# A change to a kernel

A Trainium2 kernel in raw Bass. Each change is traced through the code before it is run; then its result is given, and at the end why.

## The inputs

From the reference program:

~~~python
kernel_name = 'mk_flamingo_gated_d1_seqx_r8_4ade9b'
~~~

The reference program's inputs, by name, type and shape:

~~~text
x: float32 [64, 128, 128]
ctx_768: float32 [64, 77, 96]
mask_BxS2_bf1: bool [64, 77]
g_xattn: float32 [1]
g_ffn: float32 [1]
L0_xattn_Wq: float32 [128, 128]
L0_xattn_Wk: float32 [96, 128]
L0_xattn_Wv: float32 [96, 128]
L0_xattn_Wo: float32 [128, 128]
L0_ffn_Wg: float32 [128, 8]
L0_ffn_W11: float32 [8, 128, 256]
L0_ffn_W12: float32 [8, 128, 256]
L0_ffn_W2: float32 [8, 256, 128]
~~~

## The kernel

This version passes the check below. Parts that the changes do not touch are left out, as marked.

~~~python
from contextlib import ExitStack
import concourse.bass as bass
from concourse import mybir
P = 128
ALU = mybir.AluOpType
ACT = mybir.ActivationFunctionType
F32 = mybir.dt.float32
F32R = mybir.dt.float32r
BF16 = mybir.dt.bfloat16
U8 = mybir.dt.uint8
AX_X = mybir.AxisListType.X
HEADS = 16
TOPK = 2
U32 = mybir.dt.uint32
I32 = mybir.dt.int32
HD = 8
GROUPS = 4
HPG = HEADS // GROUPS
KA = 64
UNROLL = 4
LN_EPS = 1e-5
GATE_EPS = 1e-8
HIGH = 0xFFFFF000
MASKED = 3.3895313892515355e38
def flamingo_block(nc, x, ctx_in, mask, g_xattn, g_ffn, wq, wk, wv, wo, wg, w11, w12, w2, out):
    NB, T, D = x.shape
    C = ctx_in.shape[1]
    M = mask.shape[1]
    E, _, I = w11.shape
    KB = M - KA
    HPC = 8
    RB = HPC * KB
    NC_A = HEADS // 2
    NC_B = HEADS // HPC
    SW = HPG * M
    VW = HD + 1
    IC = I // P
    NTOK = NB * T
    TILES_PAD = E
    TILES = TOPK * NTOK // P + E
    SCALE = float(HD) ** -0.5
    assert T == P and D == P and HEADS * HD == D and RB <= P and SW <= 512
    with ExitStack() as es:
        def sb(name, shape, dt=F32):
            return es.enter_context(nc.sbuf_tensor(name, shape, dt))
        def sem(name):
            return es.enter_context(nc.semaphore(name))
        x_all = sb("x_all", [P, NB, D])
# ... lines 49 to 58 left out
        SLOTS = NTOK + P
        ROW = D + 4
        expert_in = nc.dram_tensor("expert_in", [E * SLOTS + TILES_PAD * P, ROW], F32, kind="Internal")
        expert_out = nc.dram_tensor("expert_out", [TOPK * NTOK, D], F32, kind="Internal")
        pay = sb("pay", [P, UNROLL, TOPK, ROW])
        PADDING = 1 << 20
# ... lines 65 to 72 left out
        PACK_BITS = (E * SLOTS).bit_length()
        PACK = 1 << PACK_BITS
        tile_f = sb("tile_f", [P, TILES])
        tile_i = sb("tile_i", [P, 4, TILES], I32)
        TAB_TAIL, TAB_TILES = 1, 13
# ... lines 78 to 88 left out
        YR = 4
        CB = 4
# ... lines 91 to 110 left out
        rden = sb("rden", [P, 2, HEADS])
        onorm = sb("onorm", [P, 2, HEADS, HD])
        bnst = sb("bnst", [P, 2, 2, 6])
# ... lines 114 to 119 left out
        lrt = sb("lrt", [P, 2, 3, E])
        m8 = sb("m8", [P, 2, E])
        ix8 = sb("ix8", [P, 2, E], U32)
# ... lines 123 to 130 left out
        s_x = [sem(f"s_x{i}") for i in range(6)]
# ... lines 132 to 150 left out
        pb_done = sem("pb_done")
# ... lines 152 to 157 left out
        pv_done = sem("pv_done")
        wo_done = sem("wo_done")
        rden_done = sem("rden_done")
        onorm_done = sem("onorm_done")
        wo_taken = sem("wo_taken")
        x1_done = sem("x1_done")
        m8_kept = sem("m8_kept")
        max8_done = sem("max8_done")
        ix8_done = sem("ix8_done")
        pick_done = sem("pick_done")
        row8_done = sem("row8_done")
        prow_done = sem("prow_done")
        next_done = sem("next_done")
        dest_done = sem("dest_done")
# ... lines 172 to 195 left out
        s_scaled = sem("s_scaled")
        bn1_done = sem("bn1_done")
        bn2_done = sem("bn2_done")
        mv_done = sem("mv_done")
        var_done = sem("var_done")
# ... lines 201 to 210 left out
        class Plan:
            def __init__(self, total, unroll, first, loop0, loop1, last):
                assert first % unroll == 0 and loop0 % unroll == 0 and loop1 % unroll == 0
                self.total, self.unroll, self.first, self.loop0, self.loop1, self.last = total, unroll, first, loop0, loop1, last
        class Step:
            def __init__(self, plan, j, off, looped):
                self.plan, self.j, self.off, self.looped = plan, j, off, looped
            def has(self, lag):
                return self.looped or 0 <= self.plan.unroll * self.j + self.off + lag < self.plan.total
            def at(self, n):
                return not self.looped and self.plan.unroll * self.j + self.off == n
            def n(self, k):
                return self.j * self.plan.unroll + (self.off + k)
            def par(self, lag):
                return (self.off + lag) % 2
            def slot(self, lag, ring=4):
                return (self.off + lag) % ring
            def turn(self, lag, ring=4):
                return self.j * (self.plan.unroll // ring) + (self.off + lag) // ring
        def run(eng, plan, step, before_loop=lambda: None, turn=lambda j, looped: None):
            u = plan.unroll
            for s in range(plan.first, plan.loop0):
# ... lines 233 to 247 left out
        LAGS = {
            sc_done: (0,), max_done: (0,), sub_done: (0,), exp_done: (-1,), vkq_done: (2,), vkq_copied: (2,),
            pa_done: (-1,), pb_done: (-1,), pc_done: (-1, -2), pa_copied: (-1,), pb_copied: (-1,), pc_copied: (-1, -2),
            xt_done: (3, -4), xt_copied: (3, -4), pv_done: (-1,), wo_done: (-2, -6), rden_done: (-2,), onorm_done: (-2,),
            x1_done: (-3,), wo_taken: (4, -7), bn1_done: (4,), bn2_done: (-3,), mv_done: (4, -3), var_done: (4, -3), shift_done: (4, -3),
            rstd_done: (4, -3), xn1_done: (3,), xn2_done: (-4,), pay_done: (-5,), max8_done: (-6,), ix8_done: (-6,),
            m8_kept: (-6,), pick_done: (-6,), row8_done: (-7,), prow_done: (-7,), next_done: (-7,), dest_done: (-8,),
            tok_done: (-8,), high_done: (2,), qh_done: (1,), low_done: (2,), kh_done: (2,), kl_done: (1,), vbd_done: (1,),
            xe_done: (2,), xe_copied: (2,), h_done: (0,), silu_done: (0,), f_done: (0,), w1_copied: (2,),
            y_done: (-2,), y_copied: (-2,), to_done: (-2,),
        }
        def need(eng, s, signal, step=0):
            first, last = max(LAGS[signal]), min(LAGS[signal])
            if s.looped:
                eng.wait_ge(signal, s.n(step + first + 1))
                return
            count = min(s.n(step) + first + 1, s.plan.total + first - last)
            if count > 0:
                eng.wait_ge(signal, count)
        def batch(t, s, lag):
            return t[:, bass.ds(s.n(lag), 1)] if s.looped else t[:, s.n(lag):s.n(lag) + 1]
        def rows(t, s, lag):
            return batch(t, s, lag).rearrange("p a d -> p (a d)")
        XC = [0, 2, 6, LOOP0 + 4, 29, 46, NB]
        XN = len(XC) - 1
        MASKS_FIRST = 8
        EARLY, VALUES, ROUTING = 5, 4, 8
        def spread_keys(eng, s, lag, part):
            k = s.par(lag)
            return eng.tensor_tensor(out=kbd[:, k, part, :, :], in0=(kq_high, kq_low)[part][:, k, 0:M].unsqueeze(1).to_broadcast([P, HEADS, M]),
                                     in1=khead[:, :].unsqueeze(2).to_broadcast([P, HEADS, M]), op=ALU.mult)
        with ExitStack() as ps_es:
            def pb(name, shape, dt=F32):
                return ps_es.enter_context(nc.psum_tensor(name, shape, dt))
            ps_s = pb("ps_s", [P, GROUPS, 512])
            ps_ao = pb("ps_ao", [P, 512])
            ps_bw = pb("ps_bw", [P, 512])
            ps_c = pb("ps_c", [P, 512])
# ... lines 286 to 288 left out
            def _(sp):
                def load_x(k):
                    sp.dma_start(x_all[:, XC[k]:XC[k + 1], :],
                                 x[XC[k]:XC[k + 1], :, :].rearrange("b t d -> t b d")).then_inc(s_x[k], 16)
                load_x(0)
                for dst, src in ((wv_s[0:C, :], wv), (wk_s[0:C, :], wk), (wq_s[:, :], wq)):
# ... lines 295 to 308 left out
                _, ends = nc.values_load_multi_w_load_instructions(
                    eint[0:1, 0, :], engines=[mybir.EngineType.SP], min_val=0, max_val=E * SLOTS - P,
                    skip_runtime_bounds_check_because="an expert has at most NTOK rows of its NTOK + P")
                for row in ends:
                    sp.dma_start(expert_in[bass.ds(row, P), :], padrow[:, :]).then_inc(s_tail, 16)
                sp.wait_ge(s_tail, (TILES_PAD + E) * 16)
            @block.gpsimd
            def _(pool):
# ... lines 317 to 322 left out
                pool.affine_select(out=band[:, :], in_=band[:, :], compare_op=ALU.is_ge, fill=0.0,
                                   base=0, pattern=[[-HD, HEADS]], channel_multiplier=1).then_inc(const_early, 1)
                pool.wait_ge(const_early, 4)
                pool.affine_select(out=band[:, :], in_=band[:, :], compare_op=ALU.is_ge, fill=0.0,
                                   base=HD - 1, pattern=[[HD, HEADS]], channel_multiplier=-1).then_inc(const_early, 1)
                pool.wait_ge(const_early, EARLY)
                def constants_of_values():
# ... lines 330 to 334 left out
                    pool.affine_select(out=v[:, :, 0], in_=v[:, :, 0], compare_op=ALU.is_ge, fill=0.0,
                                       base=KA - 1, pattern=[[0, HEADS // 2]], channel_multiplier=-1)
                    pool.affine_select(out=v[:, :, 1], in_=v[:, :, 1], compare_op=ALU.is_ge, fill=0.0,
                                       base=-KA, pattern=[[0, HEADS // 2]], channel_multiplier=1)
                    w = vhead[:, 1, :].rearrange("p (a b) -> p a b", b=HPC)
                    pool.affine_select(out=w, in_=w, compare_op=ALU.is_ge, fill=0.0,
# ... lines 341 to 345 left out
                    for r in range(UNROLL):
                        pool.tensor_copy(out=vbd[:, r, :, :, HD], in_=vhead[:, :, :])
                def constants_of_routing():
                    pool.memset(ustri[:, :], 1.0).then_inc(const_pool, 1)
# ... lines 350 to 372 left out
                def step(s):
                    if s.at(-3):
                        constants_of_values()
                        pool.wait_ge(const_dve, 2)
                    if s.at(1):
                        constants_of_routing()
                    if s.has(1):
# ... lines 380 to 382 left out
                    if s.has(1):
                        need(pool, s, vkq_copied, -1)
                        need(pool, s, pv_done, -2)
                        src = vkq[:, s.par(1), 0:2 * D].rearrange("p (c h d) -> p (c h) d", c=2, d=HD)
                        pool.tensor_tensor(out=vbd[:, s.slot(1), :, :, 0:HD].rearrange("p c h d -> p (c h) d"), in0=src,
                                           in1=vhead[:, :, :].rearrange("p c h -> p (c h)").unsqueeze(2).to_broadcast([P, 2 * HEADS, HD]),
                                           op=ALU.mult).then_inc(vbd_done, 1)
                    if s.has(4) or s.has(-3):
                        k = s.slot(0)
                        need(pool, s, var_done)
                        pool.tensor_tensor(out=rstd[:, k, :], in0=vare[:, k, :], in1=neg_half[:, :],
                                           op=ALU.pow).then_inc(rstd_done, 1)
                        need(pool, s, rstd_done)
                        pool.tensor_tensor(out=shift[:, k, :], in0=neg_mean[:, k, :], in1=rstd[:, k, :], op=ALU.mult).then_inc(shift_done, 1)
                    if s.has(-7):
                        k = s.par(-7)
                        need(pool, s, wo_taken)
                        need(pool, s, next_done, -1)
                        pool.tensor_tensor(out=row8[:, k, :], in0=lrt[:, s.par(0), 1, :], in1=nextrow[:, :], op=ALU.add).then_inc(row8_done, 1)
                        need(pool, s, row8_done)
                        pool.tensor_tensor(out=prow[:, k, :, :], in0=pick[:, k, :, :],
                                           in1=row8[:, k, :].unsqueeze(1).to_broadcast([P, TOPK, E]), op=ALU.mult).then_inc(prow_done, 1)
                        need(pool, s, prow_done)
                    if s.has(-8):
                        need(pool, s, pay_done, -3)
# ... lines 408 to 411 left out
                    if s.has(-7):
                        pool.tensor_tensor(out=nextrow[:, :], in0=nextrow[:, :], in1=lrt[:, s.par(0), 2, :], op=ALU.add).then_inc(next_done, 1)
                    if s.has(-8):
                        for c in range(TOPK):
# ... lines 416 to 422 left out
            def _(act):
                def load_ctx(s, lag):
                    k = s.slot(lag)
                    src = ctx_in[bass.ds(s.n(lag), 1), :, :].rearrange("a c m -> (a c) m") if s.looped else ctx_in[s.n(lag), :, :]
                    act.dma_start(ctxT[:, k, :], src).then_inc(s_ctx[k], 16)
                for b in range(FIRST + 6):
                    load_ctx(Step(attend, 0, b, False), 0)
                act.dma_start(mask_u8[:, :], mask.rearrange("b m -> (b m)").unsqueeze(0).to_broadcast([P, NB * M])).then_inc(s_mask, 16)
                act.dma_start(gains[:, 0:1], g_xattn.unsqueeze(0).to_broadcast([P, 1])).then_inc(s_g, 16)
                act.dma_start(gains[:, 1:2], g_ffn.unsqueeze(0).to_broadcast([P, 1])).then_inc(s_g, 16)
                def step(s):
                    if s.at(-1):
                        act.wait_ge(s_g, 32)
                        act.activation(gains[:, :], gains[:, :], ACT.Tanh).then_inc(const_act, 1)
                    if s.has(-4):
# ... lines 438 to 440 left out
                        k = s.slot(-1)
                        act.activation(xn2[:, s.par(-4), :], rows(x_all, s, -4), ACT.Identity, bias=shift[:, k, 1:2],
                                       scale=rstd[:, k, 1:2]).then_inc(xn2_done, 1)
                    if s.has(3):
                        need(act, s, shift_done, -1)
                        need(act, s, xt_done, -2)
                        k = s.slot(-1)
                        act.activation(xn1[:, s.par(3), :], rows(x_all, s, 3), ACT.Identity, bias=shift[:, k, 0:1],
                                       scale=rstd[:, k, 0:1]).then_inc(xn1_done, 1)
                    if s.has(-1):
# ... lines 451 to 457 left out
                    if s.has(-1):
                        need(act, s, pa_done)
                        act.activation(probT[:, 0:512], ps_ao[:, :], ACT.Copy).then_inc(pa_copied, 1)
                        need(act, s, pb_done)
                        act.activation(probT[:, 512:1024], ps_bw[:, :], ACT.Copy).then_inc(pb_copied, 1)
                    if s.has(-1) or s.has(-2):
                        need(act, s, pc_done)
                        act.activation(probT[:, 1024:1408], ps_c[:, 0:384], ACT.Copy).then_inc(pc_copied, 1)
                    if s.has(3) or s.has(-4):
                        need(act, s, xt_done)
                        act.activation(xt[:, s.par(0), :], ps_t[:, 0:2 * P], ACT.Copy).then_inc(xt_copied, 1)
# ... lines 469 to 472 left out
                    if s.has(-5):
                        if s.looped or s.has(-9):
                            act.wait_ge(scat[s.slot(-9)], (s.turn(-9) + 1) * (TOPK * 16))
                        need(act, s, xn2_done, -1)
                        if s.at(5):
                            act.wait_ge(const_pool, ROUTING)
                        act.activation(pay[:, s.slot(-5), :, 0:D], xn2[:, s.par(-5), :].unsqueeze(1).to_broadcast([P, TOPK, D]),
                                       ACT.Copy).then_inc(pay_done, 1)
                    if s.has(-6):
                        need(act, s, max8_done)
                        act.activation(rows(m8_all, s, -6), m8[:, s.par(-6), :], ACT.Copy).then_inc(m8_kept, 1)
                    if s.has(6):
                        need(act, s, vkq_done)
# ... lines 486 to 490 left out
            def _(pe):
                pe.wait_ge(const_early, 4)
                pe.wait_ge(const_dve, 1)
                def step(s):
                    if s.at(-2):
                        pe.wait_ge(s_w, 3 * 16)
                        pe.wait_ge(wk_scaled, 1)
                    if s.at(0):
                        pe.wait_ge(mask_done, 1)
                        pe.wait_ge(s_wo, 2 * 16)
                    if s.at(6):
                        pe.wait_ge(const_pool, ROUTING)
                    if s.at(MASKS_FIRST):
                        pe.wait_ge(mask_done, 2)
                    if s.has(0):
# ... lines 506 to 510 left out
                        need(pe, s, sub_done, -1)
                        bias = mask_b[0:1, bass.ds(s.n(0), 1), :] if s.looped else mask_b[0:1, s.n(0):s.n(1), :]
                        for q_part, k_part in ((0, 0), (0, 1), (1, 0)):
                            for g in range(GROUPS):
                                pe.matmul(ps_s[:, g, 0:SW], (q_high[:, k, :], kq_low[:, k, M:])[q_part],
                                          kbd[:, k, k_part, g * HPG:(g + 1) * HPG, :].rearrange("p h m -> p (h m)"),
                                          start=(q_part == 0 and k_part == 0), stop=False)
                        for g in range(GROUPS):
                            last = pe.matmul(ps_s[:, g, 0:SW], ones_b[0:1, :], bias.to_broadcast([1, HPG, M]), start=False, stop=True)
                        last.then_inc(sc_done, 1)
                    if s.has(2):
# ... lines 522 to 529 left out
                    if s.has(-1):
                        pr = prob[:, s.par(-1), :]
                        need(pe, s, exp_done)
                        need(pe, s, onorm_done)
                        for c in range(NC_A):
                            dst = (ps_ao, ps_bw)[c // 4]
                            if c == 4:
                                need(pe, s, wo_taken)
                            last = pe.transpose(dst[:, (c % 4) * P:(c % 4 + 1) * P], pr[:, c * P:(c + 1) * P], ident[:, :])
                            if c % 4 == 3:
                                last.then_inc((pa_done, pb_done)[c // 4], 1)
                    if s.has(-1) or s.has(-2):
                        need(pe, s, pc_copied, -1)
                        last = None
                        if s.has(-1):
                            for c in range(NC_B):
                                last = pe.transpose(ps_c[0:RB, c * P:(c + 1) * P], pr[:, HEADS * KA + c * RB:HEADS * KA + (c + 1) * RB], ident[:, :])
                        if s.has(-2):
                            need(pe, s, onorm_done)
                            last = pe.transpose(ps_c[:, 2 * P:3 * P],
                                                onorm[:, s.par(-2), :, :].rearrange("p h d -> p (h d)"), ident[:, :])
                        last.then_inc(pc_done, 1)
                    if s.has(3) or s.has(-4):
                        need(pe, s, vkq_copied)
                        need(pe, s, xt_copied, -1)
# ... lines 555 to 561 left out
                    if s.has(-1):
# ... lines 563 to 565 left out
                        for c in range(NC_A):
                            if c == 4:
                                need(pe, s, pb_copied)
                            pe.matmul(ps_ao[:, 2 * c * VW:2 * (c + 1) * VW], probT[:, c * P:(c + 1) * P],
                                      vb[:, 0, 2 * c:2 * c + 2, :].rearrange("p h d -> p (h d)"),
                                      start=(c == 0), stop=False)
                        need(pe, s, pc_copied)
                        for c in range(NC_B):
                            last = pe.matmul(ps_ao[:, c * HPC * VW:(c + 1) * HPC * VW],
                                             probT[0:RB, 1024 + c * P:1024 + (c + 1) * P],
                                             vb[0:RB, 1, c * HPC:(c + 1) * HPC, :].rearrange("p h d -> p (h d)"),
                                             start=False, stop=(c == NC_B - 1))
                        last.then_inc(pv_done, 1)
                    if s.has(-2) or s.has(-6):
                        need(pe, s, pc_copied)
                        need(pe, s, pb_copied)
                        need(pe, s, xt_copied, -1)
                        need(pe, s, wo_taken)
                        if s.has(-2):
                            last = pe.matmul(ps_bw[:, 0:D], probT[:, 1280:1408], wo_s[:, :], start=True, stop=True)
                        if s.has(-5):
                            last = pe.matmul(ps_bw[:, D:D + E], xt[:, 1 - s.par(0), P:2 * P], wg_s[:, :], start=True, stop=True)
                        if s.has(-6):
                            need(pe, s, pick_done)
                            for col, lhs in ((D + E, ustri), (D + 2 * E, ones_b)):
                                for k in range(TOPK):
                                    last = pe.matmul(ps_bw[:, col:col + E], lhs[:, :], pick[:, s.par(-6), k, :],
                                                     start=(k == 0), stop=(k == TOPK - 1))
                        last.then_inc(wo_done, 1)
                run(pe, attend, step)
            @block.vector
            def _(dve):
                dve.memset(ps_t[:, 0:2 * P], 0.0)
                dve.memset(ps_bw[:, D:D + 3 * E], 0.0)
                dve.memset(ps_c[:, 0:3 * P], 0.0)
                dve.memset(mv[:, :, :, :], 1.0).then_inc(const_dve, 1)
                dve.wait_ge(const_early, EARLY)
                dve.tensor_copy(out=khead[:, :], in_=band[:, :]).then_inc(const_dve, 1)
                dve.wait_ge(const_dve, 2)
                dve.wait_ge(s_x[0], 16)
                def make_mask(lo, hi):
                    dve.tensor_scalar(out=mask_b[:, lo:hi, :].rearrange("p b m -> p (b m)"), in0=mask_u8[:, lo * M:hi * M],
                                      scalar1=-1.0, scalar2=MASKED, op0=ALU.add, op1=ALU.mult).then_inc(mask_done, 1)
                def step(s):
                    if s.at(-3):
                        dve.wait_ge(s_w, 3 * 16)
                        dve.tensor_scalar(out=wk_s[0:C, :], in0=wk_s[0:C, :], scalar1=SCALE, scalar2=None,
                                          op0=ALU.mult).then_inc(wk_scaled, 1)
                    if s.at(-2):
                        dve.wait_ge(s_mask, 16)
                        make_mask(0, MASKS_FIRST)
                    if s.at(4):
                        make_mask(MASKS_FIRST, NB)
                    if s.at(3):
                        dve.wait_ge(const_act, 1)
                    if s.at(6):
                        dve.wait_ge(const_pool, ROUTING)
                    if s.has(-2):
                        need(dve, s, pv_done, -1)
                        o = ps_ao[:, 0:HEADS * VW].rearrange("p (h d) -> p h d", d=VW)
                        dve.reciprocal(out=rden[:, s.par(0), :], in_=o[:, :, HD]).then_inc(rden_done, 1)
                        need(dve, s, rden_done)
                        dve.tensor_tensor(out=onorm[:, s.par(-2), :, :], in0=o[:, :, 0:HD],
                                          in1=rden[:, s.par(0), :].unsqueeze(2).to_broadcast([P, HEADS, HD]),
                                          op=ALU.mult).then_inc(onorm_done, 1)
                    if s.has(4):
                        if not s.looped and s.n(4) in XC[1:3]:
                            dve.wait_ge(s_x[XC.index(s.n(4))], 16)
                        dve.bn_stats(out=bnst[:, s.par(0), 0, :], in_=rows(x_all, s, 4)).then_inc(bn1_done, 1)
                    if s.has(-3):
                        need(dve, s, wo_done, -1)
                        dve.scalar_tensor_tensor(out=rows(x_all, s, -3), in0=ps_bw[:, 0:D], scalar=gains[:, 0:1],
                                                 in1=rows(x_all, s, -3), op0=ALU.mult, op1=ALU.add).then_inc(x1_done, 1)
                    need(dve, s, wo_done, -1)
                    need(dve, s, next_done, -2)
                    need(dve, s, x1_done)
                    dve.tensor_copy(out=lrt[:, s.par(0), :, :].rearrange("p a e -> p (a e)"), in_=ps_bw[:, D:D + 3 * E]).then_inc(wo_taken, 1)
                    if s.has(-3):
                        dve.bn_stats(out=bnst[:, s.par(0), 1, :], in_=rows(x_all, s, -3)).then_inc(bn2_done, 1)
                    if s.has(4):
                        need(dve, s, bn1_done)
                    if s.has(-3):
                        need(dve, s, bn2_done)
                    need(dve, s, wo_taken)
                    need(dve, s, m8_kept, -2)
                    if s.has(-8):
                        need(dve, s, prow_done, -1)
                        if s.looped or s.has(-10):
                            dve.wait_ge(scat[s.slot(-10)], (s.turn(-10) + 1) * (TOPK * 16))
                        with nc.allow_low_precision(reason="one term is not zero, a whole number below 2 ** 24"):
                            dve.tensor_reduce(out=dest[:, s.par(-8), :], in_=prow[:, s.par(-8), :, :], axis=AX_X,
                                              op=ALU.add).then_inc(dest_done, 1)
                    if s.has(-6):
                        dve.max(out=m8[:, s.par(-6), :], in_=lrt[:, s.par(0), 0, :]).then_inc(max8_done, 1)
                    if s.has(4):
                        last = dve.bn_aggr(out=mv[:, s.slot(0), 0, :], in_=bnst[:, s.par(0), 0, :])
                    if s.has(-3):
                        last = dve.bn_aggr(out=mv[:, s.slot(0), 1, :], in_=bnst[:, s.par(0), 1, :])
                    if s.has(4) or s.has(-3):
                        last.then_inc(mv_done, 1)
                        need(dve, s, mv_done)
                        k = s.slot(0)
                        dve.tensor_scalar(out=neg_mean[:, k, :], in0=mv[:, k, :, 0], scalar1=-1.0, scalar2=None, op0=ALU.mult)
                        if s.has(-6):
                            need(dve, s, max8_done)
                            need(dve, s, pick_done, -2)
                        dve.tensor_scalar(out=vare[:, k, :], in0=mv[:, k, :, 1], scalar1=LN_EPS, scalar2=None,
                                          op0=ALU.add).then_inc(var_done, 1)
                    if s.has(-6):
                        if not s.has(4) and not s.has(-3):
                            need(dve, s, max8_done)
                            need(dve, s, pick_done, -2)
                        dve.max_index(out=ix8[:, s.par(-6), :], in_max=m8[:, s.par(-6), :], in_values=lrt[:, s.par(0), 0, :]).then_inc(ix8_done, 1)
                    if s.has(-6):
                        need(dve, s, ix8_done)
                        need(dve, s, prow_done, -1)
                        dve.tensor_tensor(out=pick[:, s.par(-6), :, :], in0=iota_e[:, :, :],
                                          in1=ix8[:, s.par(-6), 0:TOPK].unsqueeze(2).to_broadcast([P, TOPK, E]),
                                          op=ALU.is_equal).then_inc(pick_done, 1)
                    if s.has(0):
                        sc = ps_s[:, :, 0:SW].rearrange("p g (h m) -> p g h m", m=M)
                        need(dve, s, sc_done)
                        dve.tensor_reduce(out=smax[:, s.par(0), :].rearrange("p (g h) -> p g h", g=GROUPS), in_=sc, axis=AX_X,
                                          op=ALU.max).then_inc(max_done, 1)
                        need(dve, s, max_done)
                        need(dve, s, pc_done, -1)
                        for lo, hi in ((0, KA), (KA, M)):
                            part = prob[:, s.par(0), HEADS * lo:HEADS * hi].rearrange("p (g h m) -> p g h m", g=GROUPS, h=HPG)
                            top = smax[:, s.par(0), :].rearrange("p (g h) -> p g h", g=GROUPS).unsqueeze(3)
                            last = dve.tensor_tensor(out=part, in0=sc[:, :, :, lo:hi],
                                                     in1=top.to_broadcast([P, GROUPS, HPG, hi - lo]), op=ALU.subtract)
                        last.then_inc(sub_done, 1)
                    if s.has(2):
                        need(dve, s, sc_done)
                        need(dve, s, kl_done, -1)
                        need(dve, s, qh_done, -1)
                        need(dve, s, vkq_copied)
                        k = s.par(2)
                        both = vkq[:, k, 2 * D:2 * D + M + P]
                        dve.tensor_scalar(out=kq_high[:, k, :].bitcast(U32), in0=both.bitcast(U32), scalar1=HIGH, scalar2=None,
                                          op0=ALU.bitwise_and).then_inc(high_done, 1)
                        need(dve, s, high_done)
                        dve.tensor_tensor(out=kq_low[:, k, :], in0=both, in1=kq_high[:, k, :], op=ALU.subtract).then_inc(low_done, 1)
                        spread_keys(dve, s, 2, 0).then_inc(kh_done, 1)
                def all_x():
                    for k in range(3, XN):
                        dve.wait_ge(s_x[k], 16)
                run(dve, attend, step, all_x)
                links = [0]
                def link(ins):
                    links[0] += 1
                    ins.then_inc(s_tab, 1)
                    dve.wait_ge(s_tab, links[0])
                dve.wait_ge(m8_kept, NB)
                dve.tensor_tensor(out=gate_d[:, :, :], in0=m8_all[:, :, :],
                                  in1=m8_all[:, :, 0:1].to_broadcast([P, NB, E]), op=ALU.subtract).then_inc(s_gate_d, 1)
                dve.wait_ge(next_done, NB)
                link(dve.tensor_copy(out=eint[:, 0, :], in_=nextrow[:, :]))
                link(dve.tensor_tensor(out=etab[:, 0, :], in0=nextrow[:, :], in1=eoff[:, :], op=ALU.subtract))
                link(dve.tensor_scalar(out=eint[:, 1, :], in0=etab[:, 0, :], scalar1=float(P - 1), scalar2=None, op0=ALU.add))
                link(dve.tensor_scalar(out=eint[:, 2, :], in0=eint[:, 1, :], scalar1=7, scalar2=None, op0=ALU.arith_shift_right))
                link(dve.tensor_copy(out=etab[:, 1, :], in_=eint[:, 2, :]))
                n_j = etab[:, 1, :].unsqueeze(1).to_broadcast([P, E, E])
                link(dve.tensor_tensor(out=past[:, 0:E, :], in0=n_j, in1=lower[:, :, :], op=ALU.mult))
                dve.tensor_reduce(out=etab[:, 2, :], in_=past[:, 0:E, :], axis=AX_X, op=ALU.add)
                link(dve.tensor_scalar(out=etab[:, 3, :], in0=etab[:, 1, :], scalar1=-float(P), scalar2=float(PACK + SLOTS),
                                       op0=ALU.mult, op1=ALU.add))
                link(dve.tensor_tensor(out=past[:, :, :], in0=iota_t[:, :].unsqueeze(2).to_broadcast([P, TILES, E]),
                                       in1=etab[:, 2, :].unsqueeze(1).to_broadcast([P, TILES, E]), op=ALU.is_ge))
                link(dve.tensor_tensor(out=pastr[:, :, :], in0=past[:, :, :],
                                       in1=etab[:, 3, :].unsqueeze(1).to_broadcast([P, TILES, E]), op=ALU.mult))
                with nc.allow_low_precision(reason="whole numbers below 2 ** 24"):
                    link(dve.tensor_reduce(out=tile_i[:, 2, :], in_=pastr[:, :, :], axis=AX_X, op=ALU.add))
                link(dve.tensor_scalar(out=tile_i[:, 3, :], in0=tile_i[:, 2, :], scalar1=PACK_BITS, scalar2=None, op0=ALU.arith_shift_right))
                dve.tensor_scalar(out=tile_i[:, 0, :], in0=tile_i[:, 3, :], scalar1=float(E - 1), scalar2=None, op0=ALU.min)
                link(dve.scalar_tensor_tensor(out=tile_f[:, :], in0=tile_i[:, 3, :], scalar=-float(PACK), in1=tile_i[:, 2, :],
                                              op0=ALU.mult, op1=ALU.add))
                link(dve.scalar_tensor_tensor(out=tile_i[:, 1, :], in0=iota_t[:, :], scalar=float(P), in1=tile_f[:, :],
                                              op0=ALU.mult, op1=ALU.add))
                assert links[0] == TAB_TILES
        with ExitStack() as ps_es:
            def pb2(name, shape, dt=F32):
                return ps_es.enter_context(nc.psum_tensor(name, shape, dt))
# ... lines 749 to 751 left out
            block = ps_es.enter_context(nc.Block())
            def load_table(engine, values, which, lag, j, looped):
                n0 = j * experts.unroll
                first, last = lag, experts.unroll + lag
                if not looped:
                    first, last = max(first, -n0), min(last, TILES - n0)
                values.clear()
                if last > first:
                    cols = tile_i[0:1, which, bass.ds(n0 + first, last - first)] if looped else tile_i[0:1, which, n0 + first:n0 + last]
                    _, loaded = nc.values_load_multi_w_load_instructions(
                        cols, engines=[engine], min_val=0, max_val=(E - 1, E * SLOTS + (TILES_PAD - 1) * P)[which],
                        skip_runtime_bounds_check_because="the vector engine has clamped the experts, and the rows follow from "
                                                          "counts that add up to the tiles")
                    values.update(zip(range(first, last), loaded))
            @block.sync
            def _(sp):
                row_of = {}
                def step(s):
                    if s.has(3):
                        row = row_of[s.off + 3]
                        need(sp, s, to_done, -3)
                        sp.dma_start(xe[:, s.slot(3, 8), :], expert_in[bass.ds(row, P), :]).then_inc(xe_in[s.slot(3, 8)], 16)
                run(sp, experts, step, turn=lambda j, looped: load_table(mybir.EngineType.SP, row_of, 1, 3, j, looped))
            @block.gpsimd
            def _(pool):
                def step(s):
                    if s.has(-2) or s.has(-3):
                        need(pool, s, to_done, -1)
                    if s.has(-2):
                        need(pool, s, y_copied)
                        pool.tensor_tensor(out=to[:, s.slot(-2), :], in0=xe[:, s.slot(-2, 8), D:D + 1].bitcast(U32), in1=no_row[:, :],
                                           op=ALU.add).then_inc(to_done, 1)
                    if s.has(-3):
                        pool.indirect_dma_start(out=expert_out[:, :], out_offset=bass.IndirectOffsetOnAxis(ap=to[:, s.slot(-3), :], axis=0),
                                                in_=ye[:, s.slot(-3), :], in_offset=None, bounds_check=TOPK * NTOK - 1,
                                                oob_is_err=False).then_inc(y_out[s.slot(-3)], 16)
# ... lines 788 to 791 left out
            def _(act):
                def step(s):
                    if s.has(2):
                        need(act, s, xe_done)
                        act.activation(xeT[:, s.slot(2), :], ps_x[:, s.par(0), 0:P], ACT.Copy).then_inc(xe_copied, 1)
                    if s.has(0):
                        need(act, s, h_done)
                        need(act, s, f_done, -2)
                        act.activation(sg[:, s.par(0), :], ps_h[:, s.slot(0), 0:I], ACT.Silu).then_inc(silu_done, 1)
                run(act, experts, step)
            @block.tensor
            def _(pe):
                pe.wait_ge(s_wffn, (2 + E) * 16)
                expert_of = {}
                def step(s):
# ... lines 807 to 818 left out
                    if s.off == 0:
                        load_table(mybir.EngineType.PE, expert_of, 0, -2, s.j, s.looped)
                    if s.has(-2):
                        e = expert_of[s.off - 2]
# ... lines 823 to 830 left out
            def _(dve):
                gate_links = [0]
                def link(ins):
                    gate_links[0] += 1
                    ins.then_inc(s_gate, 1)
                    dve.wait_ge(s_gate, gate_links[0])
                def gates():
                    dve.wait_ge(s_gate_exp, 1)
                    link(dve.tensor_reduce(out=gate_s[:, 0, :], in_=gate_d[:, :, :], axis=AX_X, op=ALU.add))
                    link(dve.tensor_tensor(out=gate_s[:, 1, :], in0=gate_d[:, :, 0], in1=gate_d[:, :, 1], op=ALU.add))
                    link(dve.scalar_tensor_tensor(out=gate_s[:, 2, :], in0=gate_s[:, 0, :], scalar=GATE_EPS, in1=gate_s[:, 1, :],
                                                  op0=ALU.mult, op1=ALU.add))
                    link(dve.reciprocal(out=gate_s[:, 0, :], in_=gate_s[:, 2, :]))
                    for k in range(TOPK):
                        link(dve.scalar_tensor_tensor(out=gate_w[:, k, :], in0=gate_d[:, :, k], scalar=gains[:, 1:2], in1=gate_s[:, 0, :],
                                                      op0=ALU.mult, op1=ALU.mult))
                expert_of = {}
                def step(s):
                    if s.has(0):
                        need(dve, s, silu_done)
                        need(dve, s, y_done, -2)
                        dve.tensor_tensor(out=ff[:, s.slot(0), :], in0=sg[:, s.par(0), :], in1=ps_h[:, s.slot(0), I:2 * I],
                                          op=ALU.mult).then_inc(f_done, 1)
                    if s.has(-2):
                        if s.looped or s.has(-6):
                            dve.wait_ge(y_out[s.slot(-2)], (s.turn(-6) + 1) * 16)
                        need(dve, s, y_done)
                        dve.tensor_copy(out=ye[:, s.slot(-2), :], in_=ps_y[:, s.par(0), 0:D]).then_inc(y_copied, 1)
                    if s.off == 0:
                        load_table(mybir.EngineType.DVE, expert_of, 0, 2, s.j, s.looped)
                    if s.has(2):
                        e = expert_of[s.off + 2]
                        need(dve, s, h_done, -2)
                        dve.tensor_scalar(out=w1e[:, s.slot(2), :], in0=w1_s[:, bass.ds(e, 1), :].rearrange("p a n -> p (a n)"),
                                          scalar1=1.0, scalar2=None, op0=ALU.mult).then_inc(w1_copied, 1)
                gates()
                dve.wait_ge(s_wffn, (2 + E) * 16)
                run(dve, experts, step)
        NCH = NB // CB
        with nc.Block() as block:
            def chunk(t, j):
                return t[:, bass.ds(j * CB, CB), :]
            @block.sync
            def _(sp):
                def load(j, c):
                    for k in range(TOPK):
                        src = expert_out[bass.ds(j * (CB * T) + k * NTOK, CB * T), :].rearrange("(b t) d -> t b d", t=T)
                        sp.dma_start(yk[:, c, k, :, :], src).then_inc(s_y[c], 16)
                def store(j):
                    sp.dma_start(out[bass.ds(j * CB, CB), :, :].rearrange("b t d -> t b d"), chunk(x_all, j)).then_inc(s_out, 16)
                for c in range(YR):
                    load(c, c)
# ... lines 883 to 892 left out
            def _(act):
                with act.Fori(0, NCH // YR) as j:
                    for c in range(YR):
                        act.wait_ge(s_y[c], (j + 1) * (TOPK * 16))
                        for b in range(CB):
                            i = j * (YR * CB) + (c * CB + b)
                            last = act.activation(yk[:, c, 1, b, :], yk[:, c, 1, b, :], ACT.Copy, scale=gate_w[:, 1, bass.ds(i, 1)])
                        last.then_inc(s_scaled, 1)
            @block.vector
            def _(dve):
                with dve.Fori(0, NCH // YR) as j:
                    for c in range(YR):
                        dve.wait_ge(s_y[c], (j + 1) * (TOPK * 16))
                        x1 = chunk(x_all, j * YR + c)
                        for b in range(CB):
                            i = j * (YR * CB) + (c * CB + b)
                            last = dve.scalar_tensor_tensor(out=yk[:, c, 0, b, :], in0=yk[:, c, 0, b, :], scalar=gate_w[:, 0, bass.ds(i, 1)],
                                                            in1=x1[:, b, :], op0=ALU.mult, op1=ALU.add)
                        last.then_inc(s_half_sum, 1)
                        dve.wait_ge(s_half_sum, j * YR + (c + 1))
                        dve.wait_ge(s_scaled, j * YR + (c + 1))
                        dve.tensor_tensor(out=x1, in0=yk[:, c, 0, :, :], in1=yk[:, c, 1, :, :], op=ALU.add).then_inc(s_sum, 1)
_INS = ['x', 'ctx_768', 'mask_BxS2_bf1', 'g_xattn', 'g_ffn', 'L0_xattn_Wq', 'L0_xattn_Wk', 'L0_xattn_Wv', 'L0_xattn_Wo',
        'L0_ffn_Wg', 'L0_ffn_W11', 'L0_ffn_W12', 'L0_ffn_W2']
def kernel(**inputs):
# ... lines 918 to 922 left out
    for name in _INS:
# ... lines 924 to 932 left out
        args.append(nc.dram_tensor(f"in_{name}", a.shape, mybir.dt.from_np(a.dtype), kind="ExternalInput").ap())
    shape = arrays["in_x"].shape
    args.append(nc.dram_tensor("out", shape, F32, kind="ExternalOutput").ap())
# ... lines 936 to 939 left out
~~~

## The check

Each version is built for the chip and then run in the instruction-level simulator with its race detector on. The run must end, and the outputs must be finite and agree with the reference within bounds. A version can fail by a data race, a semaphore race, a deadlock, NaN or inf, wrong values, a read of memory that it has not written, or a refusal by the build. The simulator fills memory that was never written with NaN and refuses most reads of bytes that still belong to an earlier tile.

## Change 1, to the kernel above

~~~diff
--- before.py
+++ after.py
@@ -620,34 +620,17 @@
                         dve.wait_ge(const_act, 1)
                     if s.at(6):
                         dve.wait_ge(const_pool, ROUTING)
-                    if s.has(-2):
-                        need(dve, s, pv_done, -1)
-                        o = ps_ao[:, 0:HEADS * VW].rearrange("p (h d) -> p h d", d=VW)
-                        dve.reciprocal(out=rden[:, s.par(0), :], in_=o[:, :, HD]).then_inc(rden_done, 1)
-                        need(dve, s, rden_done)
-                        dve.tensor_tensor(out=onorm[:, s.par(-2), :, :], in0=o[:, :, 0:HD],
-                                          in1=rden[:, s.par(0), :].unsqueeze(2).to_broadcast([P, HEADS, HD]),
-                                          op=ALU.mult).then_inc(onorm_done, 1)
-                    if s.has(4):
-                        if not s.looped and s.n(4) in XC[1:3]:
-                            dve.wait_ge(s_x[XC.index(s.n(4))], 16)
-                        dve.bn_stats(out=bnst[:, s.par(0), 0, :], in_=rows(x_all, s, 4)).then_inc(bn1_done, 1)
                     if s.has(-3):
                         need(dve, s, wo_done, -1)
                         dve.scalar_tensor_tensor(out=rows(x_all, s, -3), in0=ps_bw[:, 0:D], scalar=gains[:, 0:1],
                                                  in1=rows(x_all, s, -3), op0=ALU.mult, op1=ALU.add).then_inc(x1_done, 1)
+                    if s.at(2):
+                        need(dve, s, pv_done, -1)
                     need(dve, s, wo_done, -1)
                     need(dve, s, next_done, -2)
-                    need(dve, s, x1_done)
                     dve.tensor_copy(out=lrt[:, s.par(0), :, :].rearrange("p a e -> p (a e)"), in_=ps_bw[:, D:D + 3 * E]).then_inc(wo_taken, 1)
-                    if s.has(-3):
-                        dve.bn_stats(out=bnst[:, s.par(0), 1, :], in_=rows(x_all, s, -3)).then_inc(bn2_done, 1)
-                    if s.has(4):
-                        need(dve, s, bn1_done)
-                    if s.has(-3):
-                        need(dve, s, bn2_done)
+                    need(dve, s, m8_kept, -2)
                     need(dve, s, wo_taken)
-                    need(dve, s, m8_kept, -2)
                     if s.has(-8):
                         need(dve, s, prow_done, -1)
                         if s.looped or s.has(-10):
@@ -655,30 +638,50 @@
                         with nc.allow_low_precision(reason="one term is not zero, a whole number below 2 ** 24"):
                             dve.tensor_reduce(out=dest[:, s.par(-8), :], in_=prow[:, s.par(-8), :, :], axis=AX_X,
                                               op=ALU.add).then_inc(dest_done, 1)
+                    if s.has(-3):
+                        dve.bn_stats(out=bnst[:, s.par(0), 1, :], in_=rows(x_all, s, -3)).then_inc(bn2_done, 1)
                     if s.has(-6):
                         dve.max(out=m8[:, s.par(-6), :], in_=lrt[:, s.par(0), 0, :]).then_inc(max8_done, 1)
+                    if s.has(4):
+                        if not s.looped and s.n(4) in XC[1:3]:
+                            dve.wait_ge(s_x[XC.index(s.n(4))], 16)
+                        dve.bn_stats(out=bnst[:, s.par(0), 0, :], in_=rows(x_all, s, 4)).then_inc(bn1_done, 1)
+                    if s.has(-2):
+                        need(dve, s, pv_done, -1)
+                        o = ps_ao[:, 0:HEADS * VW].rearrange("p (h d) -> p h d", d=VW)
+                        dve.reciprocal(out=rden[:, s.par(0), :], in_=o[:, :, HD]).then_inc(rden_done, 1)
+                    if s.has(-6):
+                        need(dve, s, pick_done, -2)
+                    if not s.has(-2):
+                        if s.has(4):
+                            need(dve, s, bn1_done)
+                        if s.has(-3):
+                            need(dve, s, bn2_done)
+                        if s.has(-6):
+                            need(dve, s, max8_done)
+                    if s.has(-2):
+                        need(dve, s, rden_done)
+                        dve.tensor_tensor(out=onorm[:, s.par(-2), :, :], in0=o[:, :, 0:HD],
+                                          in1=rden[:, s.par(0), :].unsqueeze(2).to_broadcast([P, HEADS, HD]),
+                                          op=ALU.mult).then_inc(onorm_done, 1)
                     if s.has(4):
                         last = dve.bn_aggr(out=mv[:, s.slot(0), 0, :], in_=bnst[:, s.par(0), 0, :])
                     if s.has(-3):
                         last = dve.bn_aggr(out=mv[:, s.slot(0), 1, :], in_=bnst[:, s.par(0), 1, :])
                     if s.has(4) or s.has(-3):
                         last.then_inc(mv_done, 1)
+                    if s.has(-6):
+                        dve.max_index(out=ix8[:, s.par(-6), :], in_max=m8[:, s.par(-6), :], in_values=lrt[:, s.par(0), 0, :]).then_inc(ix8_done, 1)
+                    if s.has(4) or s.has(-3):
                         need(dve, s, mv_done)
                         k = s.slot(0)
                         dve.tensor_scalar(out=neg_mean[:, k, :], in0=mv[:, k, :, 0], scalar1=-1.0, scalar2=None, op0=ALU.mult)
-                        if s.has(-6):
-                            need(dve, s, max8_done)
-                            need(dve, s, pick_done, -2)
                         dve.tensor_scalar(out=vare[:, k, :], in0=mv[:, k, :, 1], scalar1=LN_EPS, scalar2=None,
                                           op0=ALU.add).then_inc(var_done, 1)
                     if s.has(-6):
-                        if not s.has(4) and not s.has(-3):
-                            need(dve, s, max8_done)
-                            need(dve, s, pick_done, -2)
-                        dve.max_index(out=ix8[:, s.par(-6), :], in_max=m8[:, s.par(-6), :], in_values=lrt[:, s.par(0), 0, :]).then_inc(ix8_done, 1)
-                    if s.has(-6):
+                        if not s.has(-8):
+                            need(dve, s, prow_done, -1)
                         need(dve, s, ix8_done)
-                        need(dve, s, prow_done, -1)
                         dve.tensor_tensor(out=pick[:, s.par(-6), :, :], in0=iota_e[:, :, :],
                                           in1=ix8[:, s.par(-6), 0:TOPK].unsqueeze(2).to_broadcast([P, TOPK, E]),
                                           op=ALU.is_equal).then_inc(pick_done, 1)
~~~

### Trace

1. The hunks, in order.
 - Hunk A takes out the `has(-2)` block (reciprocal and `onorm`, bank `ps_ao`) and the `has(4)` block (`s_x` wait, `bn_stats` into `bnst[..,0,:]`) from ahead of the `x1` update.
 - It adds `if s.at(2): need(dve, s, pv_done, -1)` before the `lrt` copy.
 - It drops `need(dve, s, x1_done)`, moves `bn_stats` of `x1` down, and swaps the `m8_kept` and `wo_taken` waits. The `bn1_done` and `bn2_done` waits leave this place.
 - Hunk B, after `dest`, places `bn2`, `max`, `bn1` and the reciprocal. Next come `pick_done`, the `bn1_done`/`bn2_done`/`max8_done` waits only `if not s.has(-2)`, `rden_done`, `onorm`, and the two `bn_aggr`.
 - `max_index` moves between `mv_done`'s increment and its wait. `prow_done` is waited before `pick` only `if not s.has(-8)`.

2. Semaphore arithmetic, with n the step number. Step n's value is n+first+1, and `need(..., k)` asks for step n+k.
 - `wo_taken` is (4,-7), so step n brings it to n+5; the copy runs from n=-4 with no condition.
 - `wo_done` is (-2,-6): first at n=2, value n-1 after step n. The wait with -1 asks for n-2.
 - `pv_done` (-1) is n after step n; with -1 the wait asks for n-1.
 - `rden_done` and `onorm_done` are n-1 after step n.

3. Does the `lrt` copy still come after the previous users of bank `ps_bw`? PE writes it in step n by transposes with c>=4, after `need(pe, s, wo_taken)`, so after the copy of step n. ACT reads it under `pb_done`. PE then writes it again for `wo_done`, after `need(pe, s, pb_copied)`.
 At n=1 the copy precedes the first transposes, which wait for `wo_taken` >= 6. At n=2 the `wo_done` wait asks for 0 and orders nothing, yet PE's step 1 transposes and ACT's read are in that bank. The new `at(2)` line asks `pv_done` >= 1; PE's step 1 `pv` matmuls wait `pb_copied` first. So step 2 is ordered. At n=3 `wo_done` >= 1 is step 2's last matmul, which comes after `pb_copied` of step 2. At n=20 it asks 18, likewise. `at(2)` needs step 2 outside the loop; `s.at(6)` and `s.at(MASKS_FIRST)` (8) require the peeled part to reach further. Closed by the `at(2)` line and `wo_done`.

4. Is `x1` complete when `bn_stats` reads it, with `x1_done` no longer waited? The write is `rows(x_all, s, -3)`, followed on the same engine by the copy with `.then_inc(wo_taken, 1)`. `need(dve, s, wo_taken)` stands before the new `bn_stats`. The Trainium skill's PSUM page calls VectorE's queue strict FIFO, and its VectorE page warns that a same-engine read after write needs a semaphore or an intervening op. Here the semaphore comes from a later op on that engine. The kernel relies on that order elsewhere: two `bn_aggr` with only `last.then_inc(mv_done, 1)`, and both halves of `mv` read afterwards. At n=3 the wait is `wo_taken` >= 8, which is this step's copy.
 PE's rewriting of `ps_bw` after `wo_taken` also needs `x1`'s read to be done; the same order gives it. Closed.

5. Do `x1`, copy, `dest` and `max` lose an order that the early `pv_done` wait gave? `x1` writes row n-3, which ACT read for `xn1` at step n-6; `wo_done` of step n-1 is later on PE than `pv_done` of n-1, so it is at least as strong. `lrt[par]` is read by Pool at step n-2: `need(dve, s, next_done, -2)` stays before the copy. `m8` is read by ACT: `m8_kept` -2 is before `max`. `dest` keeps its `scat` and `prow_done` waits. Nothing is uncovered.

6. Are the `bn1`, `bn2` and `max` results complete before use when `has(-2)` holds? Order: `bn2`, `max`, `bn1`, reciprocal `.then_inc(rden_done, 1)`, then `need(dve, s, rden_done)`. The reciprocal is last, so its semaphore covers the three before it. At n=2, `rden_done` >= 1 covers `bn1`. At n=20, >= 19 covers all. The looped form asks n-2+1, the same number. At n=-4..1 no `has(-2)`: `bn1_done` is waited directly. At n=NB+2, `has(-2)` is false and `has(-3)`, `has(-6)` true: `bn2_done` and `max8_done` are waited. At NB+5 only `max8_done`. Closed on every range.

7. `onorm` reads `rden` after `rden_done`. The `ps_ao` read waits `pv_done` -1 first; PE's next `ps_ao` transposes wait `onorm_done` of step n. WAR on `onorm[par]` against PE's read at n-2: `pv_done` of n-1 follows that transpose on PE. `rden[par]` of n-2 was read before that step's `mv_done` wait, which now follows `onorm`. `o` is set under the same condition as its second use.

8. Can the later `onorm` close a cycle? PE step n stops at `onorm_done` = n-1. Ahead of it DVE now waits `wo_done`, `prow_done` of step n-1, `next_done`, `m8_kept` of n-2, and `scat` for batch n-10. PE's step n-1 tail needs `pick_done` of DVE step n-1. Pool's step n-1 needs `var_done` and `wo_taken` of n-1. ACT's step n-2 needs DVE work of n-2. None of these printed waits reaches PE step n. The scatter of batch n-10 belongs to Pool step n-2 by the -8 lag; its issuing lines are left out, but that wait precedes `pick` in both versions. No cycle.

9. `max_index` moved up: it needs `m8` (step 6), `lrt` (`wo_taken`), and `ix8[par]` free from `pick` of n-2, which `need(dve, s, pick_done, -2)` now orders. `pick` still waits `ix8_done`.
 `pick[par]` against Pool's read of batch n-8: for n>=8 `prow_done` -1 is waited at `dest`. At n=6,7 the count is n-7, that is -1 and 0, with no wait needed. PE's reads of `pick` at n-2 precede `wo_done` of n-1.

10. `bn1` moved down with its `s_x` wait: `s.n(4)` in {2, 6} at n=-2 and n=2 as before, and `all_x` runs before the loop. `bnst[par]` was last read at n-2, before `mv_done` was waited. `neg_mean`, `vare` and `mv` keep their order behind every earlier cross-engine wait.

11. No operand, shape, allocation or increment count changed, so neither space nor operand legality changes.
 The riskiest access is the `lrt` copy from `ps_bw` at step 2, and `if s.at(2): need(dve, s, pv_done, -1)` closes it. Next is `bn_stats` on `x1`, closed by `need(dve, s, wo_taken)`. The forecast is a pass; the residual doubt is the reliance on one engine's completion order.

Verdict before the run: it passes the check (chance of passing: 90 in 100).

### Result

The version passed the check.

## Why change 1 passed

A near version failed with a data race:

~~~text
PsumBankConflict: PSUM bank conflict (core 0): DVE READ(ps_bw) and the earlier PE WRITE(ps_bw) both use PSUM bank 5, partitions 0-31, and nothing orders them: the earlier instruction is PE instruction #60 and engine DVE is only synchronized with PE instructions through #52.
Prior Instruction I-1883 :  PE Matmult out=[dt.float32@ps_bw_set+384:[[512, 128], [1, 128]]] in=[dt.float32@ident_set:[[128, 128], [1, 128]], dt.float32@prob_set+896:[[2464, 128], [1, 128]]] start_tensor_calc=True stop_tensor_calc=True is_transpose=True tile_size=(128, 128) tile_position=(0, 0)  update:S[pb_done]++1
[cut]
~~~

From that version to this one:

~~~diff
--- before.py
+++ after.py
@@ -625,4 +625,6 @@
                         dve.scalar_tensor_tensor(out=rows(x_all, s, -3), in0=ps_bw[:, 0:D], scalar=gains[:, 0:1],
                                                  in1=rows(x_all, s, -3), op0=ALU.mult, op1=ALU.add).then_inc(x1_done, 1)
+                    if s.at(2):
+                        need(dve, s, pv_done, -1)
                     need(dve, s, wo_done, -1)
                     need(dve, s, next_done, -2)
~~~

The easiest place to break was the unconditional `lrt` copy from `ps_bw` at step 2. Its `need(dve, s, wo_done, -1)` asks for n-2 = 0 there, so it waits for nothing, while PE's step 1 has already put transposes c = 4 to 7 into `ps_bw`. In the earlier kernel the `has(-2)` block stood ahead of the copy, and its `need(dve, s, pv_done, -1)` covered this. The change moves that block below the copy. The new `if s.at(2): need(dve, s, pv_done, -1)` asks for 1, the last step 1 `pv` matmul, which PE issues after `need(pe, s, pb_copied)`. So both the transposes and ACT's read are over. From step 3, `wo_done` >= n-2 does this work.

The near version lacks only those two lines. Its message names a DVE read of `ps_bw` against the transpose at `ps_bw_set+384`, reading `prob_set+896` and raising `pb_done`: c = 7. The message prints no step, but the two lines act only at step 2 and wait only for PE's step 1, so it is step 1's, met by the step 2 copy.

The deciding rule is by bank and quadrant, not address: the message gives bank 5, partitions 0-31, and the Trainium skill's PSUM page says the same. Of the other moved reads, `bn_stats` of `x1` rests on `wo_taken`, and where `has(-2)` holds the reads by `bn_aggr` and `max_index` of what `bn_stats` and `max` wrote rest on `rden_done`, each raised by a later VectorE instruction than the ones it covers.

The trace in hindsight. The forecast was right. Step 3 decided it: it found that the step 2 `wo_done` wait asks for 0 and named the `at(2)` line, and the near version's run bears this out. Step 2's start at n=-4 and step 10's "`all_x` runs before the loop" rest on left-out lines, though `LAGS` and the name `before_loop` fit them; step 8 rests on left-out scatter lines. The pass settles for the simulator that no cycle arises and that a later VectorE instruction's semaphore is accepted for the earlier ones. It settles nothing about the chip, which was not run.

To carry over. When a block that contains a wait moves below a read of a shared PSUM bank, evaluate each remaining wait at the first steps: one whose count is zero there orders nothing, and where no other wait orders the read after the bank's earlier users, the moved wait, or another that covers them, must be put in for that step.
